# A change to a kernel

A Trainium2 kernel in raw Bass. Each change is traced through the code before it is run; then its result is given, and at the end why.

## The inputs

From the reference program:

~~~python
kernel_name = 'mk_pixart_resid_d2_seqx_r8_7ea5da'
~~~

The reference program's inputs, by name, type and shape:

~~~text
x: float32 [2, 512, 128]
cond_1024: float32 [2, 128]
ctx_1024: float32 [2, 77, 128]
mask_BxS_bf0: bool [2, 512]
mask_BxS2_bf0: bool [2, 77]
L0_xcond_attn1_wq: float32 [128, 1024]
L0_xcond_attn1_wk: float32 [128, 1024]
L0_xcond_attn1_wv: float32 [128, 1024]
L0_xcond_attn1_wo: float32 [1024, 128]
L0_xcond_attn1_bo: float32 [128]
L0_xcond_attn2_wq: float32 [128, 1024]
L0_xcond_attn2_wk: float32 [128, 1024]
L0_xcond_attn2_wv: float32 [128, 1024]
L0_xcond_attn2_wo: float32 [1024, 128]
L0_xcond_attn2_bo: float32 [128]
L0_xcond_ff_w1: float32 [128, 1024]
L0_xcond_ff_b1: float32 [1024]
L0_xcond_ff_w2: float32 [512, 128]
L0_xcond_ff_b2: float32 [128]
L0_xcond_norm1_w: float32 [128, 256]
L0_xcond_norm1_b: float32 [256]
L0_xcond_norm2_w: float32 [128, 256]
L0_xcond_norm2_b: float32 [256]
L0_xcond_norm3_w: float32 [128, 256]
L0_xcond_norm3_b: float32 [256]
L0_ffn_positions: int32 [128]
L0_ffn_theta: float32 [32]
L0_ffn_gamma1: float32 [128]
L0_ffn_gamma2: float32 [128]
L0_ffn_q_w: float32 [128, 1024]
L0_ffn_q_b: float32 [1024]
L0_ffn_k_w: float32 [128, 1024]
L0_ffn_k_b: float32 [1024]
L0_ffn_v_w: float32 [128, 1024]
L0_ffn_v_b: float32 [1024]
L0_ffn_o_w: float32 [1024, 128]
L0_ffn_o_b: float32 [128]
L0_ffn_router_w: float32 [128, 31]
L0_ffn_router_b: float32 [31]
L0_ffn_sh_w1: float32 [128, 128]
L0_ffn_sh_b1: float32 [128]
L0_ffn_sh_w2: float32 [128, 128]
L0_ffn_sh_b2: float32 [128]
L0_ffn_re_w1: float32 [31, 128, 128]
L0_ffn_re_b1: float32 [31, 128]
L0_ffn_re_w2: float32 [31, 128, 128]
L0_ffn_re_b2: float32 [31, 128]
L1_xcond_n1_w: float32 [6, 256, 128]
L1_xcond_n1_b: float32 [6, 256]
L1_xcond_n2_w: float32 [6, 256, 128]
L1_xcond_n2_b: float32 [6, 256]
L1_xcond_n3_w: float32 [6, 256, 128]
L1_xcond_n3_b: float32 [6, 256]
L1_xcond_qkv_w: float32 [6, 384, 128]
L1_xcond_so_w: float32 [6, 128, 128]
L1_xcond_cq_w: float32 [6, 128, 128]
L1_xcond_ck_w: float32 [6, 128, 128]
L1_xcond_cv_w: float32 [6, 128, 128]
L1_xcond_co_w: float32 [6, 128, 128]
L1_xcond_f1_w: float32 [6, 512, 128]
L1_xcond_f1_b: float32 [6, 512]
L1_xcond_f2_w: float32 [6, 128, 512]
L1_xcond_f2_b: float32 [6, 128]
L1_ffn_gate_w: float32 [64, 128]
L1_ffn_gate_bias: float32 [64]
L1_ffn_We_gate: float32 [64, 128, 64]
L1_ffn_We_up: float32 [64, 128, 64]
L1_ffn_We_down: float32 [64, 64, 128]
L1_ffn_Ws_gate: float32 [128, 64]
L1_ffn_Ws_up: float32 [128, 64]
L1_ffn_Ws_down: float32 [64, 128]
~~~

## The kernel

This version passes the check below. Parts that the changes do not touch are left out, as marked.

~~~python
from contextlib import ExitStack
import numpy as np
import concourse.bass as bass
from concourse import mybir
ALU = mybir.AluOpType
ACT = mybir.ActivationFunctionType
AX = mybir.AxisListType
F32 = mybir.dt.float32
BF16 = mybir.dt.bfloat16
I32 = mybir.dt.int32
U8 = mybir.dt.uint8
P = 128
B = 2
S = 512
TB = S // P
T = B * TB
CTX = 77
H = 16
DH = 64
PAIRS = H // 2
LAYERS = 6
HD = 8
EPS = 1e-5
NEG = -1.0e30
# ... lines 25 to 34 left out
R_BO1, R_BO2, R_FB2, R_OB, R_G1, R_G2, R_F2B = range(7)
# ... lines 36 to 41 stand in the diff
TOPK_PAD = 40
# ... lines 43 to 46 left out
class Chain:
    def __init__(self, eng, sem):
        self.eng, self.sem, self.base, self.n = eng, sem, 0, 0
    def step(self, ins):
        ins.then_inc(self.sem, 1)
        self.n += 1
        return ins
    def after(self, ins):
        self.step(ins)
        self.eng.wait_ge(self.sem, self.base + self.n)
# ... lines 57 to 77 left out
def norm_steps(c, dve, m, src, dst, n, rms=False, row=None, apart=None):
# ... lines 79 to 89 left out
    for t in range(n):
        if rms:
            ins = dve.scalar_tensor_tensor(dst(t), src(t), m.rs[:, t:t + 1], row, ALU.mult, ALU.mult)
# ... lines 93 to 96 left out
    for bank in banks:
        last = pe.matmul(m.ps[:, bank, :], lhsT=m.zero[:, 0:P], rhs=m.zero[:], start=False, stop=True)
# ... lines 99 to 104 left out
        def sb(name, shape, dt=F32):
            return ctx.enter_context(nc.sbuf_tensor(name, shape, dt))
# ... lines 107 to 115 left out
        m.sb, m.sem = sb, sem
# ... lines 117 to 126 left out
        m.ident = sb("ident", [P, P])
# ... lines 128 to 132 left out
        m.rows = sb("rows", [P, ROWS, P])
        m.ps = ctx.enter_context(nc.psum_tensor("ps", [P, 8, 512], F32))
# ... lines 135 to 199 left out
    order = m.sem(name + "_order")
# ... lines 201 to 236 left out
    qk_ready, v_ready = sem("qk_ready"), sem("v_ready")
    roped = sem("roped")
    s_done, max_done = sem("s_done"), sem("max_done")
    nm_ready, nm_turned, nmT_ready = sem("nm_ready"), sem("nm_turned"), sem("nmT_ready")
    st_done, exp_done, pv_done = sem("st_done"), sem("exp_done"), sem("pv_done")
    cn_ready, c_turned, cT_ready = sem("cn_ready"), sem("c_turned"), sem("cT_ready")
    out_done, y_added = sem("out_done"), sem("y_added")
    ones_set, order, passed = sem("ones_set"), sem("order"), sem("passed")
# ... lines 245 to 315 left out
            def scores(p, u):
                b, h = units[u]
                d0 = DH * h
                if h == 0:
                    pe.wait_ge(qk_ready, (p * B + b) * 2 + 2)
                for g, tiles in enumerate(groups):
                    i = u * NG + g
                    if i >= 2:
                        pe.wait_ge(max_done, p * U * NG + i - 1)
                    elif u == 0:
                        pe.wait_ge(qk_ready if rope is None else roped, (p + 1) * B * (2 if rope is None else 4))
                    for s, t in enumerate(tiles):
                        n = keys(t)
                        last = pe.matmul(m.ps[:, i % 2, s * NK:s * NK + n],
                                         lhsT=qT[d0:d0 + DH, b, t * P:(t + 1) * P],
                                         rhs=kT[d0:d0 + DH, b, 0:n], start=True, stop=not causal)
                        if causal:
                            last = pe.matmul(m.ps[:, i % 2, n - P:n], lhsT=m.identb[:], rhs=m.maskq[:],
                                             start=False, stop=True)
                    last.then_inc(s_done, 1)
# ... lines 336 to 345 left out
            def scores_T(p, u):
                b, h = units[u]
                d0 = DH * h
                if h == 0:
                    pe.wait_ge(nmT_ready, p * B + b + 1)
                for j, (k0, kn) in enumerate(key_tiles):
                    i = u * KT + j
                    if i >= 2:
                        pe.wait_ge(exp_done, p * U * KT + i - 1)
                    q0 = first_q(j)
                    bank = m.ps[0:kn, 2 + i % 2, q0:S]
                    pe.matmul(bank, lhsT=kT[d0:d0 + DH, b, k0:k0 + kn], rhs=qT[d0:d0 + DH, b, q0:S],
                              start=True, stop=False)
                    last = pe.matmul(bank, lhsT=ones2[:, 0:kn], rhs=nmT[:, b, h, q0:S], start=False,
                                     stop=not causal)
                    if causal:
                        last = pe.matmul(m.ps[0:kn, 2 + i % 2, q0:q0 + P], lhsT=m.identb[:], rhs=m.maskk[:],
                                         start=False, stop=True)
                    last.then_inc(st_done, 1)
            def weigh(p, u):
                b, h = units[u]
                if h == 0:
                    pe.wait_ge(v_ready, p * B + b + 1)
                pe.wait_ge(exp_done, (p * U + u + 1) * KT)
                if u >= 2:
                    pe.wait_ge(cn_ready, p * U + u - 1)
                for t in range(TB):
                    js = [j for j in range(KT) if first_q(j) <= t * P]
                    for j in js:
                        kn = key_tiles[j][1]
                        last = pe.matmul(m.ps[:, 4 + u % 2, t * (DH + 1):(t + 1) * (DH + 1)],
                                         lhsT=prob[0:kn, u % 2, j, t * P:(t + 1) * P],
                                         rhs=v[0:kn, b, j, h, :], start=j == 0, stop=j == js[-1])
                last.then_inc(pv_done, 1)
# ... lines 380 to 427 left out
            def exps(p, u):
                if u >= 2:
                    act.wait_ge(pv_done, p * U + u - 1)
                for j, (k0, kn) in enumerate(key_tiles):
                    q0 = first_q(j)
                    act.wait_ge(st_done, (p * U + u) * KT + j + 1)
                    act.activation(prob[0:kn, u % 2, j, q0:S], m.ps[0:kn, 2 + (u * KT + j) % 2, q0:S], ACT.Exp,
                                   scale=HALF).then_inc(exp_done, 1)
# ... lines 436 to 475 left out
            def row_max(p, u):
                b, h = units[u]
                for g, tiles in enumerate(groups):
                    i = u * NG + g
                    n = keys(tiles[0])
                    dve.wait_ge(s_done, p * U * NG + i + 1)
                    dve.tensor_reduce(nm[:, b, h, tiles[0]:tiles[-1] + 1],
                                      m.ps[:, i % 2, 0:len(tiles) * n].rearrange("p (t k) -> p t k", k=n),
                                      AX.X, ALU.max, negate=True).then_inc(max_done, 1)
# ... lines 485 to 531 left out
    loaded, g_done, a_done, gelu_done, u_ready, f_done, y_added = \
# ... lines 533 to 590 left out
    loaded, order, reduced, done, zeroed, masked = (sem(s) for s in
                                                   ("loaded", "order", "reduced", "done", "zeroed", "masked"))
# ... lines 593 to 653 left out
    loaded, logits_done, l_ready, e_done, order, gates_ready, turned, gT_ready, sel_set, sel_made = \
# ... lines 655 to 724 left out
def experts_b(nc, a, m, gT, gT32, sel):
    sem = lambda s: m.sem("B4_" + s)
    w_loaded, b_loaded, up_done, gb_done, gelu_done, h_ready, down_done = \
        (sem(s) for s in ("w_loaded0", "b_loaded", "up_done", "gb_done", "gelu_done", "h_ready", "down_done"))
    acc_ready, acc_turned, order, closed = sem("acc_ready"), sem("acc_turned"), sem("order"), sem("closed")
# ... lines 730 to 732 left out
    with nc.sbuf_tensor("B4_w", [P, UN, EW], F32) as w, nc.sbuf_tensor("B4_b2", [E_MOE, P], F32) as b2, \
            nc.sbuf_tensor("B4_g", [P, B, S], F32) as g, nc.sbuf_tensor("B4_h", [P, B, S], F32) as h, \
            nc.sbuf_tensor("B4_acc", [P, B, S], F32) as acc, nc.Block() as block:
# ... lines 736 to 779 left out
        def _(dve):
            with dve.Fori(0, E_MOE // UN) as i:
                for k in range(UN):
                    e = i * UN + k
                    for b in range(B):
                        dve.wait_ge(gelu_done, e * B + b + 1)
                        dve.wait_ge(gb_done, e * B + b + 1)
                        dve.tensor_tensor(h[:, b, :], g[:, b, :], m.ps[:, 2 + b, :], ALU.mult).then_inc(h_ready, 1)
# ... lines 788 to 798 left out
def stage_c(nc, a, m):
# ... lines 800 to 805 left out
    with ExitStack() as held:
# ... lines 807 to 828 stand in the diff
        kc = sb("kc", [P, B, H, CTX], BF16)
        cos, sin = sb("cos", [P, S]), sb("sin", [P, S])
        rot = sb("rot", [P, 2, 2, S])
        full = sb("full", [P, 2, S])
# ... lines 833 to 849 stand in the diff
        u = sb("u", [P, 4, S])
        ps = m.ps
        SCALE = 1.0 / float(np.sqrt(np.float32(HD)))
        UNITS = LAYERS * B
        HP = H // 2
# ... lines 855 to 860 stand in the diff
                sp.dma_start(cos[:], a["C_cos"]).then_inc(const_loaded, 16)
# ... lines 862 to 864 left out
                sp.dma_start(mrow[MASK_ROW:MASK_ROW + 1], a["mask_rows"].rearrange("(o b) s -> o b s", o=1))\
                    .then_inc(const_loaded, 16)
                sp.dma_start(mrowc[MASK_ROW:MASK_ROW + 1], a["maskc_rows"].rearrange("(o b) s -> o b s", o=1))\
                    .then_inc(const_loaded, 16)
                def load(part, l):
                    c0, c1 = LOADS[part]
                    sem = (wqkv_loaded, wcross_loaded, wff_loaded)[part]
                    sp.dma_start(w[:, c0:c1], a["C_w"][l][:, c0:c1]).then_inc(sem, 16)
                def stack(n, b, k):
                    kdst = (ks, kc)[k]
                    for i, (p12, p3, stacked) in enumerate(((q_p12[k], q_p3[k], q_stacked[k]),
                                                            (k_p12[k], k_p3[k], k_stacked[k]))):
                        width = NK[k] if i else S
                        for part in range(3):
                            if part < 2:
                                sp.wait_ge(p12, n * 2 + part + 1)
                            else:
                                sp.wait_ge(p3, n + 1)
                            for r, combo in enumerate(COMBOS):
# ... lines 884 to 894 stand in the diff
                        if b == 0 and reload:
# ... lines 896 to 900 left out
                    if b == 1 and reload:
                        sp.wait_ge(out_done[1], n + 1)
                        load(1, l + 1)
                        sp.wait_ge(f2_done, n + 1)
# ... lines 905 to 911 stand in the diff
                    unit(l * B, l, 0)
                    unit(l * B + 1, l, 1)
                unit(UNITS - 2, LAYERS - 1, 0, reload=False)
# ... lines 915 to 926 stand in the diff
                    pool.tensor_tensor(f, rot[:, 1, 0, 0:NK[k]], rot[:, 1, 1, 0:NK[k]], ALU.add)\
                        .then_inc(k_sum[k], 1)
                    pool.wait_ge(k_p12[k], n * 2 + 1)
# ... lines 930 to 939 stand in the diff
                    keys(n, 1)
                keys(0, 0)
                with pool.Fori(0, UNITS - 1) as n:
                    unit(n)
                unit(UNITS - 1, last=True)
            @block.tensor
            def _(pe):
# ... lines 947 to 951 left out
                def project(n, k):
                    if k == 0:
                        pe.wait_ge(wqkv_loaded, (n // B + 1) * 16)
                    else:
                        pe.wait_ge(wcross_loaded, (n // B + 1) * 16)
                        pe.wait_ge(ctx_copied, n + 1)
                    pe.wait_ge(hT_ready[k], n + 1)
                    for i, col in enumerate((QCOL[k], KCOL[k])):
                        source = ctxb[:] if k and i else hT[:]
                        for r in range(2):
                            last = pe.matmul(ps[:, 2 * i + r, 0:source.shape[1]],
                                             lhsT=w[:, col + r * P:col + (r + 1) * P], rhs=source,
                                             start=True, stop=True)
                        last.then_inc(proj_done[k], 1)
                    if k:
                        pe.matmul(ps[0:CTX, 4, 0:P], lhsT=ctxb[:], rhs=w[:, LCV:LCV + P], start=True, stop=True)\
                            .then_inc(v_done[1], 1)
                    else:
                        for t in range(TB):
                            last = pe.matmul(ps[:, 4, t * P:(t + 1) * P], lhsT=hT[:, t * P:(t + 1) * P],
# ... lines 972 to 1023 stand in the diff
# ... lines 1024 to 1026 left out
                def cross_max(n, b, hp):
                    for j in range(2):
                        h = 2 * hp + j
                        pe.wait_ge(max_done[1], n * H + h - 1 + CREDIT)
                        for t in range(TB):
# ... lines 1032 to 1052 stand in the diff
                    if k == 0:
                        pe.wait_ge(wcross_loaded, (n // B + 1) * 16)
                    pe.wait_ge(cT_ready[k], n + 1)
# ... lines 1056 to 1058 left out
                    last.then_inc(out_done[k], 1)
                def rest(n, b):
# ... lines 1061 to 1063 left out
                    stacks_there(n, 1)
# ... lines 1065 to 1080 stand in the diff
                    pe.wait_ge(hT_ready[2], n + 1)
                    for i in range(4):
                        pe.matmul(ps[:, i, :], lhsT=w[:, LF1 + i * P:LF1 + (i + 1) * P], rhs=hT[:],
                                  start=True, stop=True).then_inc(f1_done, 1)
                    for t in range(TB):
                        for i in range(4):
                            if t == 0:
                                pe.wait_ge(gelu_done, n * 4 + i + 1)
                            last = pe.matmul(ps[:, 4, t * P:(t + 1) * P], lhsT=u[:, i, t * P:(t + 1) * P],
                                             rhs=w[:, LF2 + i * P:LF2 + (i + 1) * P], start=i == 0, stop=i == 3)
                    last.then_inc(f2_done, 1)
# ... lines 1092 to 1105 stand in the diff
                    begin(n + 1)
# ... lines 1107 to 1110 left out
                pe.wait_ge(ff_added, UNITS - 1)
                self_attention(UNITS - 1, 1, False)
                rest(UNITS - 1, 1)
            @block.scalar
            def _(act):
                def copy_norm(n, i):
# ... lines 1117 to 1119 left out
                    act.activation(hT[:], ps[:, 7, :], ACT.Identity, bias=m.aff[:, k, 1, bass.ds(b, 1)],
                                   scale=m.aff[:, k, 0, bass.ds(b, 1)]).then_inc(hT_ready[i], 1)
                def split(n, k):
                    for i, (whole, p12) in enumerate(((q_sum[k], q_p12[k]), (k_sum[k], k_p12[k]))):
                        act.wait_ge(whole, n + 1)
                        width = NK[k] if i else S
                        act.activation(parts[:, i, 0, 0:width], full[:, i, 0:width], ACT.Copy).then_inc(p12, 1)
                    for i, (left, p12) in enumerate(((q_rem[k], q_p12[k]), (k_rem[k], k_p12[k]))):
                        act.wait_ge(left, n + 1)
                        width = NK[k] if i else S
                        act.activation(parts[:, i, 1, 0:width], rem[:, i, 0:width], ACT.Copy).then_inc(p12, 1)
# ... lines 1131 to 1137 stand in the diff
                            last = act.activation(va[:, b, t, :, 0:HD],
# ... lines 1139 to 1159 stand in the diff
                def begin(n):
# ... lines 1161 to 1163 left out
                def rest(n, last=False):
                    copy_context(n, 0)
                    copy_norm(n, 1)
# ... lines 1167 to 1179 stand in the diff
                        act.wait_ge(f1_done, n * 4 + i + 1)
# ... lines 1181 to 1189 stand in the diff
                begin(0)
                copy_max(0, 0)
                with act.Fori(0, UNITS - 1) as n:
# ... lines 1193 to 1196 left out
                self_exps(UNITS - 1)
                rest(UNITS - 1, last=True)
            @block.vector
            def _(dve):
                c = Chain(dve, order)
                def norm(n, i):
# ... lines 1203 to 1205 left out
                    dve.sem_inc(xn_ready[i], 1)
                def rotate(n, k):
                    for i in range(2):
                        width = NK[k] if i else S
                        dve.wait_ge(proj_done[k], n * 2 + i + 1)
                        for r, table in enumerate((cos, sin)):
                            dve.tensor_tensor(rot[:, i, r, 0:width], ps[:, 2 * i + r, 0:width], table[:, 0:width],
                                              ALU.mult).then_inc(roped[k], 1)
# ... lines 1214 to 1218 left out
                        .then_inc(q_rem[k], 1)
# ... lines 1220 to 1234 stand in the diff
                    c.after(dve.tensor_copy(nmp[:, :, 0, :], by_tile))
# ... lines 1236 to 1265 stand in the diff
                    dve.wait_ge(out_done[0], n + 1)
# ... lines 1267 to 1269 left out
                    with dve.Fori(0, HP) as hp:
                        for j in range(2):
                            h = 2 * hp + j
                            dve.wait_ge(s_done[1], n * H + h + 1)
                            dve.tensor_reduce(nm[:, h, :], ps[:, j, 0:TB * CTX]
# ... lines 1275 to 1283 stand in the diff
                    norm(n, 2)
                    for t in range(TB):
                        y = m.y[:, b * TB + t, :]
                        c.after(dve.tensor_tensor(y, y, m.rows[:, R_F2B + n // B, :], ALU.add))
# ... lines 1288 to 1301 stand in the diff
                    for t in range(TB):
                        dve_ins = dve.tensor_copy(va[:, b, t, :, HD:HD + 1],
                                                  valid[:, b, t:t + 1].rearrange("p (h o) -> p h o", o=1)
# ... lines 1305 to 1319 stand in the diff
                    norm(n + 1, 0)
# ... lines 1321 to 1323 left out
                    c.loop_end(UNITS - 1)
                self_attention(UNITS - 1, False)
                rest(UNITS - 1)
                c.after(dve.tensor_tensor(m.x[:], m.x[:], m.y[:], ALU.add))
C_STEPS = 3 * 24 + 2 + 2 + 16
def stage_d(nc, a, m):
    norm_block(nc, m, "D0n", first_only=True)
    with nc.sbuf_tensor("D_gT", [P, 2, T * P], BF16) as gT, nc.sbuf_tensor("D_sel", [P, PAIR_D, P], BF16) as sel:
        router_d(nc, a, m, gT, sel)
        experts_d(nc, a, m, gT, sel)
def router_d(nc, a, m, gT, sel):
    sem = lambda s: m.sem("D1_" + s)
    loaded, logits_done, scored, order, w_ready, turned, gT_ready, sel_set, sel_made = \
        (sem(s) for s in ("loaded", "logits_done", "scored", "order", "w_ready", "turned", "gT_ready",
# ... lines 1338 to 1340 left out
    sb = lambda n, sh, dt=F32: nc.sbuf_tensor("D1_" + n, sh, dt)
# ... lines 1342 to 1427 left out
def experts_d(nc, a, m, gT, sel):
# ... lines 1429 to 1431 left out
    w_loaded, gate_done, up_done, wb_done, silu_done, mid_done, h_ready, down_done, acc_ready, acc_turned, order = \
# ... lines 1433 to 1436 left out
    with nc.sbuf_tensor("D2_w", [P, UN, 3, P], F32) as w, nc.sbuf_tensor("D2_ws", [P, 3, P], F32) as ws, \
# ... lines 1438 to 1528 left out
    nb = [i[f"{a}norm{k}_b"] for k in (1, 2, 3)] + [i[f"{c}n{k}_b"][l] for l in range(LAYERS) for k in (1, 2, 3)]
# ... lines 1530 to 1544 left out
    order = (np.arange(H)[:, None] * DH + even_odd).reshape(-1)
# ... lines 1546 to 1574 left out
    row = np.repeat(np.arange(HD), H)
# ... lines 1576 to 1591 left out
~~~

## The check

Each version is built for the chip and then run in the instruction-level simulator with its race detector on. The run must end, and the outputs must be finite and agree with the reference within bounds. A version can fail by a data race, a semaphore race, a deadlock, NaN or inf, wrong values, a read of memory that it has not written, or a refusal by the build. The simulator fills memory that was never written with NaN and refuses most reads of bytes that still belong to an earlier tile.

## Change 1, to the kernel above

~~~diff
--- before.py
+++ after.py
@@ -36,6 +36,9 @@
 ROWS = 6 + LAYERS
 COMBOS = ((0, 0), (1, 0), (0, 1), (2, 0), (1, 1), (0, 2))
 MASK_ROW = 64
+QUAD = 4
+QUADS = H // QUAD
+VW = P // QUAD
 MAX_ROW = 65
 E_MOE = 32
 E_R = 31
@@ -807,22 +810,23 @@
         def sb(name, shape, dt=F32):
             return held.enter_context(nc.sbuf_tensor("C_" + name, shape, dt))
         (zeroed, ones_set, const_loaded, valid_ready, wqkv_loaded, wcross_loaded, wff_loaded,
-         gelu_done, f1_done, f2_done, order, ctx_copied, ff_added, pe_passed, dve_passed) = \
+         gelu_done, f1_done, f2_done, order, ctx_copied, ff_added, pe_passed, dve_passed, rows_ready,
+         rows_stacked, vq_ready, pool_passed) = \
             (m.sem("C_" + n) for n in
              ("zeroed", "ones_set", "const_loaded", "valid_ready", "wqkv_loaded", "wcross_loaded",
              "wff_loaded", "gelu_done", "f1_done", "f2_done", "order", "ctx_copied", "ff_added",
-             "pe_passed", "dve_passed"))
+             "pe_passed", "dve_passed", "rows_ready", "rows_stacked", "vq_ready", "pool_passed"))
         (xn_ready, turned, hT_ready) = \
             ([m.sem(f"C_{n}{i}") for i in range(3)] for n in
              ("xn_ready", "turned", "hT_ready"))
         (proj_done, v_done, v_ready, roped, q_sum, k_sum, q_p12, k_p12, q_rem, k_rem, q_p3, k_p3,
          q_stacked, k_stacked, s_done, max_done, nm_ready, nm_turned, nmT_ready, max_stacked, st_done,
-         exp_done, pv_done, pv_copied, cn_ready, c_turned, cT_ready, out_done) = \
+         exp_done, pv_done, pv_copied, cw_turned, cn_ready, c_turned, cT_ready, out_done) = \
             ([m.sem(f"C_{n}{i}") for i in range(2)] for n in
              ("proj_done", "v_done", "v_ready", "roped", "q_sum", "k_sum", "q_p12", "k_p12", "q_rem",
              "k_rem", "q_p3", "k_p3", "q_stacked", "k_stacked", "s_done", "max_done", "nm_ready",
              "nm_turned", "nmT_ready", "max_stacked", "st_done", "exp_done", "pv_done", "pv_copied",
-             "cn_ready", "c_turned", "cT_ready", "out_done"))
+             "cw_turned", "cn_ready", "c_turned", "cT_ready", "out_done"))
         w = sb("w", [P, LW])
         qs = sb("qs", [P, B, H, S], BF16)
         ks = sb("ks", [P, B, H, S], BF16)
@@ -833,17 +837,21 @@
         rem = sb("rem", [P, 2, S])
         parts = sb("parts", [P, 2, 3, S], BF16)
         va = sb("va", [P, B, TB, H, HD + 1])
-        vc = sb("vc", [CTX, H, HD + 1])
+        vq = sb("vq", [P, TB, QUAD, VW])
+        vc = sb("vc", [P, H, VW])
         valid = sb("valid", [P, B, TB])
         validc = sb("validc", [CTX, B])
         mk, mkc = sb("mk", [P, B, TB], U8), sb("mkc", [CTX, B], U8)
         mrow, mrowc = sb("mrow", [MASK_ROW + 1, B, S], U8), sb("mrowc", [MASK_ROW + 1, B, CTX], U8)
+        qrow = sb("qrow", [96, S], BF16)
+        krow, kcrow = sb("krow", [96, B, S], BF16), sb("kcrow", [96, B, CTX], BF16)
+        no_max = sb("no_max", [2 * H, S], BF16)
         nm = sb("nm", [P, H, TB])
         nmp = sb("nmp", [P, TB, 2, H], BF16)
         nmT = sb("nmT", [2 * H, S], BF16)
-        prob = sb("prob", [P, 2, TB, S])
-        craw = sb("craw", [P, TB, H, HD + 1])
-        rden = sb("rden", [P, TB, H])
+        prob = sb("prob", [P, 2, QUAD, S])
+        cw = sb("cw", [P, QUADS, S])
+        rden = sb("rden", [P, QUADS, TB * QUAD])
         cn, cT = sb("cn", [P, TB, P]), sb("cT", [P, S])
         hT = sb("hT", [P, S])
         ctxb = sb("ctxb", [P, CTX])
@@ -855,6 +863,8 @@
         NK, KT = (S, CTX), (TB, 1)
         QCOL, KCOL, VCOL, OCOL = (LQ, LCQ), (LK, LCK), (LV, LCV), (LSO, LCO)
         CREDIT = 2
+        ZEROED = 6
+        PV_CREDIT = 4
         with nc.Block() as block:
             @block.sync
             def _(sp):
@@ -884,11 +894,11 @@
                                 if combo[i] == part:
                                     dst = (qs, kdst)[i][r * HD:(r + 1) * HD, b, :, 0:width]
                                     sp.dma_start(dst, parts[:, i, part, 0:width]).then_inc(stacked, 16)
+                            if k == 0 and i == 0 and part == 0:
+                                sp.dma_start(qs[MAX_ROW:MAX_ROW + 2, b, :, :], no_max[:]).then_inc(stacked, 16)
                 def stack_max(n, b, k):
                     sp.wait_ge(nmT_ready[k], n + 1)
-                    for part in range(2):
-                        sp.dma_start(qs[MAX_ROW + part:MAX_ROW + part + 1, b, :, :],
-                                     nmT[part * H:(part + 1) * H, :]).then_inc(max_stacked[k], 16)
+                    sp.dma_start(qs[MAX_ROW:MAX_ROW + 2, b, :, :], nmT[:]).then_inc(max_stacked[k], 16)
                 def unit(n, l, b, last=False, reload=True):
                     if not last:
                         stack(n + 1, 1 - b, 0)
@@ -905,7 +915,15 @@
                         load(2, l + 1)
                 for part in range(3):
                     load(part, 0)
-                sp.wait_ge(zeroed, 3)
+                sp.wait_ge(zeroed, ZEROED)
+                sp.wait_ge(rows_ready, 1)
+                rows = slice(MASK_ROW, 96)
+                every = lambda x, width: x.rearrange("p (h s) -> p h s", h=1).broadcast_to([32, H, width])
+                for b in range(B):
+                    sp.dma_start(qs[rows, b, :, :], every(qrow[rows, :], S)).then_inc(rows_stacked, 16)
+                    sp.dma_start(ks[rows, b, :, :], every(krow[rows, b, :], S)).then_inc(rows_stacked, 16)
+                    sp.dma_start(kc[rows, b, :, :], every(kcrow[rows, b, :], CTX)).then_inc(rows_stacked, 16)
+                sp.wait_ge(rows_stacked, 96)
                 stack(0, 0, 0)
                 stack_max(0, 0, 0)
                 with sp.Fori(0, LAYERS - 1) as l:
@@ -915,12 +933,14 @@
                 unit(UNITS - 1, LAYERS - 1, 1, last=True, reload=False)
             @block.gpsimd
             def _(pool):
-                for one in (qs, ks, kc):
+                for one in (qrow, krow, kcrow):
+                    pool.memset(one[MASK_ROW:96], 0.0).then_inc(ones_set, 1)
+                pool.wait_ge(ones_set, 3)
+                for one, count in ((qrow, 1), (krow, 3), (kcrow, 3)):
+                    pool.memset(one[MASK_ROW:MASK_ROW + count], 1.0).then_inc(ones_set, 1)
+                pool.wait_ge(ones_set, 6)
+                for one in (no_max, ks, kc, vq, vc):
                     pool.memset(one[:], 0.0).then_inc(zeroed, 1)
-                pool.wait_ge(zeroed, 3)
-                pool.memset(qs[MASK_ROW:MASK_ROW + 1], 1.0).then_inc(ones_set, 1)
-                pool.memset(ks[MASK_ROW:MASK_ROW + 3], 1.0).then_inc(ones_set, 1)
-                pool.memset(kc[MASK_ROW:MASK_ROW + 3], 1.0).then_inc(ones_set, 1)
                 def keys(n, k):
                     f, r, p = full[:, 1, 0:NK[k]], rem[:, 1, 0:NK[k]], parts[:, 1, :, 0:NK[k]]
                     pool.wait_ge(roped[k], n * 4 + 4)
@@ -930,10 +950,19 @@
                     pool.tensor_tensor(r, f, p[:, 0, :], ALU.subtract).then_inc(k_rem[k], 1)
                     pool.wait_ge(k_p12[k], n * 2 + 2)
                     pool.tensor_tensor(p[:, 2, :], r, p[:, 1, :], ALU.subtract).then_inc(k_p3[k], 1)
+                def quad_values(n, b, q):
+                    for kt in range(TB):
+                        pool.wait_ge(pv_done[0], (n * QUADS + q) * TB + kt - TB + 1 + PV_CREDIT)
+                        pool.tensor_copy(vq[:, kt, :, 0:HD + 1], va[:, b, kt, bass.ds(q * QUAD, QUAD), :])\
+                            .then_inc(vq_ready, 1)
                 def unit(n, last=False):
+                    b = n % B
                     if not last:
                         keys(n + 1, 0)
-                    b = n % B
+                    pool.wait_ge(v_ready[0], n + 1)
+                    pool.sem_inc(pool_passed, 1)
+                    with pool.Fori(0, QUADS) as q:
+                        quad_values(n, b, q)
                     if last:
                         pool.wait_ge(v_done[1], UNITS - 1)
                     pool.tensor_copy(ctxb[:], m.ctxT[:, b, :]).then_inc(ctx_copied, 1)
@@ -972,52 +1001,55 @@
                                              rhs=w[:, LV:LV + P], start=True, stop=True)
                         last.then_inc(v_done[0], 1)
                 def stacks_there(n, k):
-                    pe.wait_ge(q_stacked[k], (n + 1) * 16 * len(COMBOS))
+                    pe.wait_ge(q_stacked[k], (n + 1) * 16 * (len(COMBOS) + 1 - k))
                     pe.wait_ge(k_stacked[k], (n + 1) * 16 * len(COMBOS))
                     pe.wait_ge(roped[k], n * 4 + 4)
                     pe.wait_ge(v_ready[k], n + 1)
                     pe.sem_inc(pe_passed, 1)
-                def scores(n, b, h, j, g):
-                    i = 2 * j + g
-                    pe.wait_ge(max_done[0], (n * H + h - j) * 2 + i - 1 + CREDIT)
+                def scores(n, b, h, g):
+                    pe.wait_ge(max_done[0], (n * H + h) * 2 + g - 1 + CREDIT)
                     for t in (2 * g, 2 * g + 1):
-                        last = pe.matmul(ps[:, 2 * (i % 2) + t % 2, :], lhsT=qs[0:MAX_ROW, b, h, t * P:(t + 1) * P],
-                                         rhs=ks[0:MAX_ROW, b, h, :], start=True, stop=True)
+                        last = pe.matmul(ps[:, t, :], lhsT=qs[:, b, h, t * P:(t + 1) * P], rhs=ks[:, b, h, :],
+                                         start=True, stop=True)
                     last.then_inc(s_done[0], 1)
-                def scores_T(n, b, h, j, kt):
-                    i = 4 * j + kt
-                    pe.wait_ge(exp_done[0], (n * H + h - j) * TB + i - 1 + CREDIT)
-                    pe.matmul(ps[:, 4 + i % 2, :], lhsT=ks[0:MAX_ROW + 2, b, h, kt * P:(kt + 1) * P],
-                              rhs=qs[0:MAX_ROW + 2, b, h, :],
-                              start=True, stop=True).then_inc(st_done[0], 1)
-                def weigh(n, b, h, j, t):
-                    if t == 0:
-                        pe.wait_ge(exp_done[0], (n * H + h + 1) * TB + CREDIT)
-                        pe.wait_ge(pv_copied[0], n * H + h - 1 + CREDIT)
+                def scores_T(n, b, q, kt, j):
+                    i = kt * QUAD + j
+                    pe.wait_ge(exp_done[0], (n * QUADS + q) * TB * QUAD + i - 1 + CREDIT)
+                    pe.matmul(ps[:, 4 + j % 2, :], lhsT=ks[:, b, q * QUAD + j, kt * P:(kt + 1) * P],
+                              rhs=qs[:, b, q * QUAD + j, :], start=True, stop=True).then_inc(st_done[0], 1)
+                def weigh(n, q, kt):
+                    slot = (n * QUADS + q) * TB + kt
+                    pe.wait_ge(exp_done[0], (slot + 1) * QUAD + CREDIT)
+                    pe.wait_ge(vq_ready, slot + 1)
+                    if kt == 0:
+                        pe.wait_ge(pv_copied[0], n * QUADS + q - 1 + CREDIT)
+                    for j in range(QUAD):
+                        last = pe.matmul(ps[j * VW:(j + 1) * VW, 6, :], lhsT=vq[:, kt, j, :],
+                                         rhs=prob[:, kt % 2, j, :], start=kt == 0, stop=kt == TB - 1)
+                    last.then_inc(pv_done[0], 1)
+                def quad(n, b, nb, nxt, q, first=False):
                     for kt in range(TB):
-                        last = pe.matmul(ps[:, 6 + j, t * (HD + 1):(t + 1) * (HD + 1)],
-                                         lhsT=prob[:, j, kt, t * P:(t + 1) * P], rhs=va[:, b, kt, h, :],
-                                         start=kt == 0, stop=kt == TB - 1)
-                    if t == TB - 1:
-                        last.then_inc(pv_done[0], 1)
-                def heads(n, b, nb, nxt, hp, first=False):
-                    for j in range(2):
-                        h = 2 * hp + j
-                        for q in range(TB):
-                            scores_T(n, b, h, j, q)
-                            if nxt and q % 2 == 0:
-                                scores(n + 1, nb, h, j, q // 2)
-                            if not (first and j == 0):
-                                weigh(n, b, h - 1, 1 - j, q)
+                        scores_T(n, b, q, kt, 0)
+                        if nxt:
+                            scores(n + 1, nb, q * QUAD + kt, 0)
+                        scores_T(n, b, q, kt, 1)
+                        if kt:
+                            weigh(n, q, kt - 1)
+                        elif not first:
+                            weigh(n, q - 1, TB - 1)
+                        scores_T(n, b, q, kt, 2)
+                        if nxt:
+                            scores(n + 1, nb, q * QUAD + kt, 1)
+                        scores_T(n, b, q, kt, 3)
                 def self_attention(n, b, nxt):
-                    pe.wait_ge(max_stacked[0], (n + 1) * 32)
+                    pe.wait_ge(max_stacked[0], (n + 1) * 16)
                     nb = (n + 1) % B
-                    heads(n, b, nb, nxt, 0, first=True)
                     pe.sem_inc(pe_passed, 1)
-                    with pe.Fori(1, HP) as hp:
-                        heads(n, b, nb, nxt, hp)
-                    for t in range(TB):
-                        weigh(n, b, H - 1, 1, t)
+                    quad(n, b, nb, nxt, 0, first=True)
+                    pe.sem_inc(pe_passed, 1)
+                    with pe.Fori(1, QUADS) as q:
+                        quad(n, b, nb, nxt, q)
+                    weigh(n, QUADS - 1, TB - 1)
                 def turn_max(n, k):
                     pe.wait_ge(nm_ready[k], n + 1)
                     out = ps[0:2 * H, 5, :].bitcast(BF16)
@@ -1032,21 +1064,27 @@
                             last = pe.matmul(ps[:, j, t * CTX:(t + 1) * CTX], lhsT=qs[0:MAX_ROW, b, h, t * P:(t + 1) * P],
                                              rhs=kc[0:MAX_ROW, b, h, :], start=True, stop=True)
                         last.then_inc(s_done[1], 1)
-                def cross_T(n, b, h, j):
-                    pe.wait_ge(exp_done[1], n * H + h - 1 + CREDIT)
-                    pe.matmul(ps[0:CTX, 2 + j, :], lhsT=kc[0:MAX_ROW + 2, b, h, :],
-                              rhs=qs[0:MAX_ROW + 2, b, h, :],
-                              start=True, stop=True).then_inc(st_done[1], 1)
-                def cross_weigh(n, b, h, j):
-                    pe.wait_ge(exp_done[1], n * H + h + 1 + CREDIT)
-                    pe.wait_ge(pv_copied[1], n * H + h - 1 + CREDIT)
-                    for t in range(TB):
-                        last = pe.matmul(ps[:, 6 + j, t * (HD + 1):(t + 1) * (HD + 1)],
-                                         lhsT=prob[0:CTX, j, 0, t * P:(t + 1) * P], rhs=vc[:, h, :],
-                                         start=True, stop=True)
+                def cross_T(n, b, i):
+                    pe.wait_ge(exp_done[1], n * HP + i - 1 + CREDIT)
+                    for j in range(2):
+                        last = pe.matmul(ps[0:CTX, 2 * (i % 2) + j, :], lhsT=kc[:, b, 2 * i + j, :],
+                                         rhs=qs[:, b, 2 * i + j, :], start=True, stop=True)
+                    last.then_inc(st_done[1], 1)
+                def cross_weigh(n, q):
+                    pe.wait_ge(exp_done[1], n * HP + 2 * q + 2 + CREDIT)
+                    pe.wait_ge(pv_copied[1], n * QUADS + q - 1 + CREDIT)
+                    for j in range(QUAD):
+                        last = pe.matmul(ps[j * VW:(j + 1) * VW, 6 + q % 2, :], lhsT=vc[:, q * QUAD + j, :],
+                                         rhs=prob[:, q % 2, j, :], start=True, stop=True)
                     last.then_inc(pv_done[1], 1)
                 def output(n, k):
-                    pe.wait_ge(cn_ready[k], n + 1)
+                    for q in range(QUADS):
+                        pe.wait_ge(pv_copied[k], n * QUADS + q + 1 + CREDIT)
+                        for t in range(TB):
+                            last = pe.transpose(ps[:, q, t * P:(t + 1) * P], cw[:, q, t * P:(t + 1) * P],
+                                                m.ident[:])
+                        last.then_inc(cw_turned[k], 1)
+                    pe.wait_ge(cn_ready[k], (n + 1) * QUADS)
                     for t in range(TB):
                         last = pe.transpose(ps[:, 4, t * P:(t + 1) * P], cn[:, t, :], m.ident[:])
                     last.then_inc(c_turned[k], 1)
@@ -1065,16 +1103,12 @@
                     with pe.Fori(0, HP) as hp:
                         cross_max(n, b, hp)
                     turn_max(n, 1)
-                    pe.wait_ge(max_stacked[1], (n + 1) * 32)
-                    cross_T(n, b, 0, 0)
-                    cross_T(n, b, 1, 1)
-                    cross_weigh(n, b, 0, 0)
-                    with pe.Fori(1, HP) as hp:
-                        cross_T(n, b, 2 * hp, 0)
-                        cross_weigh(n, b, 2 * hp - 1, 1)
-                        cross_T(n, b, 2 * hp + 1, 1)
-                        cross_weigh(n, b, 2 * hp, 0)
-                    cross_weigh(n, b, H - 1, 1)
+                    pe.wait_ge(max_stacked[1], (n + 1) * 16)
+                    for i in range(HP):
+                        cross_T(n, b, i)
+                        if i >= 2 and i % 2 == 0:
+                            cross_weigh(n, i // 2 - 1)
+                    cross_weigh(n, QUADS - 1)
                     output(n, 1)
                     turn_norm(n, 2)
                     pe.wait_ge(wff_loaded, (n // B + 1) * 16)
@@ -1092,14 +1126,15 @@
                 def begin(n):
                     turn_norm(n, 0)
                     project(n, 0)
-                pe.wait_ge(ones_set, 3)
+                pe.wait_ge(zeroed, ZEROED)
+                pe.wait_ge(rows_stacked, 96)
                 pe.wait_ge(valid_ready, 4)
                 begin(0)
                 stacks_there(0, 0)
                 with pe.Fori(0, HP) as hp:
                     for j in range(2):
-                        scores(0, 0, 2 * hp + j, j, 0)
-                        scores(0, 0, 2 * hp + j, j, 1)
+                        scores(0, 0, 2 * hp + j, 0)
+                        scores(0, 0, 2 * hp + j, 1)
                 turn_max(0, 0)
                 with pe.Fori(0, UNITS - 1) as n:
                     b = n % B
@@ -1131,7 +1166,7 @@
                 def values(n, b, k):
                     act.wait_ge(v_done[k], n + 1)
                     if k:
-                        last = act.activation(vc[:, :, 0:HD], ps[0:CTX, 4, 0:P].rearrange("p (h d) -> p h d", d=HD),
+                        last = act.activation(vc[0:CTX, :, 0:HD], ps[0:CTX, 4, 0:P].rearrange("p (h d) -> p h d", d=HD),
                                               ACT.Copy, scale=validc[:, bass.ds(b, 1)])
                     else:
                         for t in range(TB):
@@ -1139,21 +1174,23 @@
                                                   ps[:, 4, t * P:(t + 1) * P].rearrange("p (h d) -> p h d", d=HD),
                                                   ACT.Copy, scale=valid[:, b, t:t + 1])
                     if k:
-                        last = act.activation(vc[:, :, HD:HD + 1], validc[:, bass.ds(b, 1)]
+                        last = act.activation(vc[0:CTX, :, HD:HD + 1], validc[:, bass.ds(b, 1)]
                                               .rearrange("p (h o) -> p h o", o=1).broadcast_to([CTX, H, 1]), ACT.Copy)
                     last.then_inc(v_ready[k], 1)
                 def copy_max(n, k, last=False):
                     act.wait_ge(nm_turned[k], n + 1)
                     if k == 1:
-                        act.wait_ge(max_stacked[0], UNITS * 32 if last else (n + 2) * 32)
+                        act.wait_ge(max_stacked[0], UNITS * 16 if last else (n + 2) * 16)
                     act.activation(nmT[:], ps[0:2 * H, 5, :].bitcast(BF16)[:, 0:S], ACT.Copy)\
                         .then_inc(nmT_ready[k], 1)
-                def exps(n, h, j):
-                    act.wait_ge(pv_done[0], n * H + h - 1 + CREDIT)
+                def exps(n, q):
                     for kt in range(TB):
-                        act.wait_ge(st_done[0], (n * H + h) * TB + kt + 1)
-                        act.activation(prob[:, j, kt, :], ps[:, 4 + kt % 2, :], ACT.Exp, scale=SCALE)\
-                            .then_inc(exp_done[0], 1)
+                        slot = (n * QUADS + q) * TB + kt
+                        act.wait_ge(pv_done[0], slot - 1 + PV_CREDIT)
+                        for j in range(QUAD):
+                            act.wait_ge(st_done[0], slot * QUAD + j + 1)
+                            act.activation(prob[:, kt % 2, j, :], ps[:, 4 + j % 2, :], ACT.Exp, scale=SCALE)\
+                                .then_inc(exp_done[0], 1)
                 def copy_context(n, k):
                     act.wait_ge(c_turned[k], n + 1)
                     act.activation(cT[:], ps[:, 4, :], ACT.Copy).then_inc(cT_ready[k], 1)
@@ -1167,13 +1204,14 @@
                     values(n, n % B, 1)
                     split(n, 1)
                     copy_max(n, 1, last)
-                    with act.Fori(0, HP) as hp:
-                        for j in range(2):
-                            h = 2 * hp + j
-                            act.wait_ge(pv_done[1], n * H + h - 1 + CREDIT)
-                            act.wait_ge(st_done[1], n * H + h + 1)
-                            act.activation(prob[0:CTX, j, 0, :], ps[0:CTX, 2 + j, :], ACT.Exp, scale=SCALE)\
-                                .then_inc(exp_done[1], 1)
+                    for i in range(HP):
+                        q, pair = i // 2, i % 2
+                        if pair == 0:
+                            act.wait_ge(pv_done[1], n * QUADS + q - 1 + CREDIT)
+                        act.wait_ge(st_done[1], n * HP + i + 1)
+                        act.activation(prob[0:CTX, q % 2, 2 * pair:2 * pair + 2, :],
+                                       ps[0:CTX, 2 * pair:2 * pair + 2, :], ACT.Exp, scale=SCALE)\
+                            .then_inc(exp_done[1], 1)
                     copy_context(n, 1)
                     copy_norm(n, 2)
                     for i in range(4):
@@ -1181,9 +1219,8 @@
                         act.activation(u[:, i, :], ps[:, i, :], ACT.Gelu, bias=w[:, LB1 + i:LB1 + i + 1])\
                             .then_inc(gelu_done, 1)
                 def self_exps(n):
-                    with act.Fori(0, HP) as hp:
-                        for j in range(2):
-                            exps(n, 2 * hp + j, j)
+                    with act.Fori(0, QUADS) as q:
+                        exps(n, q)
                 for k in range(2):
                     act.sem_inc(exp_done[k], CREDIT)
                 act.wait_ge(valid_ready, 4)
@@ -1220,15 +1257,16 @@
                     dve.wait_ge(q_p12[k], n * 2 + 2)
                     dve.tensor_tensor(parts[:, 0, 2, :], rem[:, 0, :], parts[:, 0, 1, :], ALU.subtract)\
                         .then_inc(q_p3[k], 1)
-                def row_max(n, h, j, g):
-                    i = 2 * j + g
+                def row_max(n, h, g):
                     dve.wait_ge(s_done[0], (n * H + h) * 2 + g + 1)
-                    dve.tensor_reduce(nm[:, h, 2 * g:2 * g + 2], ps[:, 2 * (i % 2):2 * (i % 2) + 2, :],
+                    dve.tensor_reduce(nm[:, h, 2 * g:2 * g + 2], ps[:, 2 * g:2 * g + 2, :],
                                       AX.X, ALU.max, negate=True).then_inc(max_done[0], 1)
-                def copy_products(n, h, j, k):
-                    dve.wait_ge(pv_done[k], n * H + h + 1 + CREDIT)
-                    dve.tensor_copy(craw[:, :, h, :], ps[:, 6 + j, 0:TB * (HD + 1)]
-                                    .rearrange("p (t d) -> p t d", d=HD + 1)).then_inc(pv_copied[k], 1)
+                def copy_sums(n, q, k):
+                    if k == 0:
+                        dve.wait_ge(pv_done[0], (n * QUADS + q + 1) * TB + PV_CREDIT)
+                    else:
+                        dve.wait_ge(pv_done[1], n * QUADS + q + 1 + CREDIT)
+                    dve.tensor_copy(cw[:, q, :], ps[:, 6 + (q % 2 if k else 0), :]).then_inc(pv_copied[k], 1)
                 def split_max(n, k):
                     dve.wait_ge(max_done[k], (n + 1) * H * (2 if k == 0 else 1) + CREDIT)
                     by_tile = nm[:].rearrange("p h t -> p t h")
@@ -1236,30 +1274,34 @@
                     dve.tensor_tensor(nmp[:, :, 1, :], by_tile, nmp[:, :, 0, :], ALU.subtract)\
                         .then_inc(nm_ready[k], 1)
                 def normalise(n, k):
-                    dve.wait_ge(pv_copied[k], (n + 1) * H + CREDIT)
-                    c.after(dve.reciprocal(rden[:], craw[:, :, :, HD]))
-                    dve.tensor_tensor(cn[:].rearrange("p t (h d) -> p t h d", d=HD), craw[:, :, :, 0:HD],
-                                      rden[:].rearrange("p t (h o) -> p t h o", o=1)
-                                      .broadcast_to([P, TB, H, HD]), ALU.mult).then_inc(cn_ready[k], 1)
+                    by_head = lambda q: ps[:, q, :].rearrange("p (t j d) -> p t j d", t=TB, j=QUAD)
+                    dve.wait_ge(cw_turned[k], (n + 1) * QUADS)
+                    c.after(dve.reciprocal(rden[:], ps[:, 0:QUADS, :].rearrange("p q (i d) -> p q i d", d=VW)
+                                           [:, :, :, HD]))
+                    for q in range(QUADS):
+                        dve.tensor_tensor(cn[:, :, q * QUAD * HD:(q + 1) * QUAD * HD]
+                                          .rearrange("p t (j d) -> p t j d", d=HD), by_head(q)[:, :, :, 0:HD],
+                                          rden[:, q, :].rearrange("p (t j o) -> p t j o", t=TB, o=1)
+                                          .broadcast_to([P, TB, QUAD, HD]), ALU.mult).then_inc(cn_ready[k], 1)
                 def add_bank(bank, b):
                     for t in range(TB):
                         y = m.y[:, b * TB + t, :]
                         c.after(dve.tensor_tensor(y, y, ps[:, bank, t * P:(t + 1) * P], ALU.add))
-                def heads(n, nxt, hp, first=False):
-                    for j in range(2):
-                        h = 2 * hp + j
+                def quad(n, nxt, q, first=False):
+                    for kt in range(TB):
                         if nxt:
-                            row_max(n + 1, h, j, 0)
-                            row_max(n + 1, h, j, 1)
-                        if not (first and j == 0):
-                            copy_products(n, h - 1, 1 - j, 0)
+                            row_max(n + 1, q * QUAD + kt, 0)
+                        if kt == 0 and not first:
+                            copy_sums(n, q - 1, 0)
+                        if nxt:
+                            row_max(n + 1, q * QUAD + kt, 1)
                 def self_attention(n, nxt):
-                    heads(n, nxt, 0, first=True)
-                    with dve.Fori(1, HP) as hp:
-                        heads(n, nxt, hp)
+                    quad(n, nxt, 0, first=True)
+                    with dve.Fori(1, QUADS) as q:
+                        quad(n, nxt, q)
                     if nxt:
                         split_max(n + 1, 0)
-                    copy_products(n, H - 1, 1, 0)
+                    copy_sums(n, QUADS - 1, 0)
                 def rest(n):
                     b = n % B
                     normalise(n, 0)
@@ -1275,9 +1317,8 @@
                                               .rearrange("p (t k) -> p t k", k=CTX), AX.X, ALU.max, negate=True)\
                                 .then_inc(max_done[1], 1)
                     split_max(n, 1)
-                    with dve.Fori(0, HP) as hp:
-                        for j in range(2):
-                            copy_products(n, 2 * hp + j, j, 1)
+                    for q in range(QUADS):
+                        copy_sums(n, q, 1)
                     normalise(n, 1)
                     dve.wait_ge(out_done[1], n + 1)
                     add_bank(5, b)
@@ -1288,14 +1329,13 @@
                     dve.wait_ge(f2_done, n + 1)
                     add_bank(4, b)
                     dve.sem_inc(ff_added, 1)
-                dve.wait_ge(zeroed, 3)
-                dve.wait_ge(ones_set, 3)
+                dve.memset(qs[:], 0.0).then_inc(zeroed, 1)
+                dve.wait_ge(ones_set, 6)
                 dve.wait_ge(const_loaded, 96)
                 row = slice(MASK_ROW, MASK_ROW + 1)
-                for b in range(B):
-                    for one, source, width in ((ks, mrow, S), (kc, mrowc, CTX)):
-                        c.step(dve.tensor_scalar(one[row, b, :, :], source[row, b:b + 1, :]
-                                                 .broadcast_to([1, H, width]), NEG, None, ALU.mult))
+                c.step(dve.tensor_scalar(krow[row], mrow[row], NEG, None, ALU.mult))
+                c.after(dve.tensor_scalar(kcrow[row], mrowc[row], NEG, None, ALU.mult))
+                dve.sem_inc(rows_ready, 1)
                 c.after(dve.tensor_scalar(valid[:], mk[:], -1.0, 1.0, ALU.mult, ALU.add))
                 c.after(dve.tensor_scalar(validc[:], mkc[:], -1.0, 1.0, ALU.mult, ALU.add))
                 for b in range(B):
@@ -1305,15 +1345,17 @@
                                                   .broadcast_to([P, H, 1]))
                         c.after(dve_ins)
                 dve.sem_inc(valid_ready, 4)
-                for sems in (max_done, pv_copied, pv_done):
+                for sems in (max_done, pv_copied):
                     for k in range(2):
                         dve.sem_inc(sems[k], CREDIT)
+                dve.sem_inc(pv_done[0], PV_CREDIT)
+                dve.sem_inc(pv_done[1], CREDIT)
                 norm(0, 0)
                 rotate(0, 0)
                 with dve.Fori(0, HP) as hp:
                     for j in range(2):
-                        row_max(0, 2 * hp + j, j, 0)
-                        row_max(0, 2 * hp + j, j, 1)
+                        row_max(0, 2 * hp + j, 0)
+                        row_max(0, 2 * hp + j, 1)
                 split_max(0, 0)
                 with dve.Fori(0, UNITS - 1) as n:
                     c.loop(n, C_STEPS)
~~~

### Trace

1. Hunks in order.
 - Constants: `QUAD`=4, `QUADS`=4, `VW`=32.
 - Semaphores: `rows_ready`, `rows_stacked`, `vq_ready`, `pool_passed`, `cw_turned`.
 - Buffers: `vq`, a wider `vc`, `qrow`, `krow`, `kcrow`, `no_max`, `prob` [P,2,QUAD,S], `cw` for `craw`, new `rden`.
 - sync: a `no_max` DMA in `stack`, one DMA in `stack_max`, six row DMAs.
 - gpsimd: row memsets, `zeroed`, `quad_values` into `vq`.
 - tensor: K=128 scores; `weigh` into bank 6 by column tiles; cross pairs in banks 0 to 3; `cw` transposes into banks 0 to 3.
 - scalar: `exps` per quad slot; cross exps over two banks.
 - vector: `copy_sums`, `normalise` from PSUM, `quad`, set-up, credits.

2. Set-up. The pool gives `ones_set` 3 zero memsets, waits for 3, then gives 3 more. Vector waits for 6, writes `krow[row]` with `c.step` and `kcrow[row]` with `c.after`, then raises `rows_ready`. `zeroed` gets 5 from the pool and 1 from vector's `qs` memset, which is `ZEROED`=6. The sync engine waits for both, issues 2×3 DMAs of 16 = 96 and waits for 96; the tensor engine waits for 96 too. Closed by `pe.wait_ge(rows_stacked, 96)`.

3. Does K=128 add garbage? `ks` row 64 is the mask, 65 and 66 are ones, 67 to 127 zero; `qs` row 64 is one, 67 to 127 zero. Rows 65 and 66 of `qs` must be zero for `scores` and hold the negated maxima for `scores_T`. The `no_max` DMA clears them in `stack(n+1, ..., 0)` and counts on `q_stacked[0]`: 7 DMAs, which agrees with `len(COMBOS) + 1 - k`. `stack_max` follows `nmT_ready`, which follows every reduction of those scores. [2,16,512] from [32,512] keeps partition-major order, part 0 then part 1. One DMA gives 16, and every `max_stacked` wait now uses 16. Closes.

4. `prob` slots. Slot s uses `kt % 2`, so weigh s-2 must be done. `exps` waits for `slot - 1 + 4`; after weighs 0..s-2 the value is 4+s-1 = s+3. Equal.

5. `vq`. `quad_values` waits for slot-4+1+4 = slot+1; after weigh slot-4 the value is 4+slot-3 = slot+1. Equal. For the first slot the value 4 from the credit meets 1. `weigh` waits for `vq_ready` slot+1. Columns 9 to 31 are zero from the memset, covered by `zeroed`. Source `va` is covered by `v_ready[0]`. The pool does `keys(n + 1, 0)` before blocking on `pv_done`, so the stacks of n+1 can finish and no cycle appears.

6. `weigh` output: `ps[j * VW:(j + 1) * VW, 6, :]`, M=32, start partitions 0, 32, 64, 96. The Trainium skill's PSUM page says a first matmul clears only its bank in the quadrants it writes, so four open groups in four quadrants of bank 6 do not disturb each other. Legal and numerically right.

7. Who frees bank 6 between quads? The guard is `if kt == 0: pe.wait_ge(pv_copied[0], n * QUADS + q - 1 + CREDIT)`. With CREDIT=2 this is 4n+q+1. `pv_copied[0]` starts at 2, and after the copies of quads 0..q-1 of unit n it stands at 4n+q+2. The wait thus needs only copies through quad q-2. For n=0, q=1 it waits for 2, which the credit alone meets; for q=2 it waits for 3, the copy of quad 0 only. A distance of two fits two banks, as the old `6 + j` had. Now self-attention uses one: `weigh` writes bank 6 always and `copy_sums` reads `ps[:, 6 + (q % 2 if k else 0), :]`, bank 6 for k=0.

8. Could another edge order `copy_sums(n, q-1, 0)` before `weigh(n, q, 0)`? On the tensor engine `weigh(n, q, 0)` is issued in quad q at kt=1, after `scores_T(..., 0)`, `scores(n + 1, 4q+1, 0)` and `scores_T(..., 1)`.
 - `scores` with item s=2(4q+1) (offset by the unit) waits for s+1, so s-1 reductions, through item s-2 = (4q, g=0).
 - Vector's order in quad q is `row_max(4q, 0)`, `copy_sums(q - 1)`, `row_max(4q, 1)`. The reduction awaited stands before the copy. The score that waits for (4q, 1) is `scores(4q+1, 1)`, issued after the weigh.
 - `exp_done` comes from scalar, which waits for `st_done` and `pv_done`, neither raised by the copy.
 - `vq_ready` comes from the pool, which waits for `pv_done` only.
 - In the last unit `nxt` is False and there are no scores at all.
 Nothing orders the copy's read before the overwrite. The write is four start=True matmuls over the same bytes, same bank and, together, all four quadrants. The PSUM page makes a tensor write beside a vector read of one bank × quadrant a collision.

9. Cross side: `6 + q % 2` has two banks, and the waits `n * QUADS + q - 1 + CREDIT` fit it. `prob[:, q % 2, j, :]` partitions 77 to 127 hold finite self-attention exps, multiplied by zero rows of `vc`. Cross exps wait for `st_done[1]` n*8+i+1, and bank pairs alternate with a two-deep `exp_done` guard. Closes.

10. `output` writes banks 0 to 3, last read by `row_max(n+1, ...)`. Its `pv_copied` wait for q=0 does not cover the last reductions. The loop's lines 1107 to 1110 are left out; scalar's `copy_max(n, 1)` needs `max_stacked[0]` of n+1, so `turn_max(n+1, 0)` with its `nm_ready` wait must come before the tensor engine's cross maximum, and `rest` takes no flag for the last unit, which places it before `rest`. That wait follows all reductions. Probably closed.

11. `normalise`: `cw_turned` gets 4 per unit; the layout (t, j, d) with d=8 as denominator matches the transposes; each tensor_tensor has one PSUM input. `cn_ready` gets 4 and is awaited as `(n + 1) * QUADS`. `cw` is rewritten for k=1 only after the k=0 `cw_turned` wait. One chained step per call, as before, so `C_STEPS` holds.

12. Space: growth is about 14 KiB per partition; the total cannot be formed, but the printed large buffers leave room below 208 KiB. No operand was found illegal.

13. Ranking: the only fault found is bank 6, reached first in unit 0 at quad 1. On time the copy may well finish while four exps run, so values could come out right, but no semaphore orders it. The forecast is a data race between `copy_sums` of quad q-1 and `weigh` of quad q.

Verdict before the run: it fails with a data race (chance of passing: 9 in 100).

### Result

The version failed with a data race.

~~~text
PsumBankConflict: PSUM bank conflict (core 0): PE WRITE(ps) and the earlier DVE READ(ps) both use PSUM bank 6, partitions 0-31, and nothing orders them: the earlier instruction is DVE instruction #1279 and engine PE is only synchronized with DVE instructions through #1278.
Prior Instruction I-6269 : DVE TensorCopy out=[dt.float32@C_cw_set:R[DVE_tmp_6274][[2048, 128], [1, 512]]] in=[dt.float32@ps_set+3072:[[4096, 128], [1, 512]]]  update:S[C_pv_copied0]++1
Current Instruction I-4120 :  PE Matmult wait:S[C_pv_copied0]>=R[PE_tmp_4117] out=[dt.float32@ps_set+3072:[[4096, 32], [1, 512]]] in=[dt.float32@C_prob_set:[[4096, 128], [1, 512]], dt.float32@C_vq_set:[[512, 128], [1, 32]]] start_tensor_calc=True stop_tensor_calc=False tile_size=(128, 32) tile_position=(0, 0) 
~~~

## Trying a fix

Steps 7 and 8 found it: `PE WRITE(ps)` is the first matmul of `weigh`, `DVE READ(ps)` is `copy_sums`, both in bank 6. DVE instruction #1279 is the copy left out by `- 1`. With one bank, the wait must count it.

~~~diff
--- before.py
+++ after.py
@@ -1023,5 +1023,5 @@
                     pe.wait_ge(vq_ready, slot + 1)
                     if kt == 0:
-                        pe.wait_ge(pv_copied[0], n * QUADS + q - 1 + CREDIT)
+                        pe.wait_ge(pv_copied[0], n * QUADS + q + CREDIT)
                     for j in range(QUAD):
                         last = pe.matmul(ps[j * VW:(j + 1) * VW, 6, :], lhsT=vq[:, kt, j, :],
~~~

The wait becomes 4n+q+2, exactly the count after quad q-1's copy. The new risk is a cycle, but that copy needs only `weigh(n, q - 1, TB - 1)` and `row_max(n + 1, 4q, 0)`, whose producers stand earlier on the tensor engine. The cross waits keep distance two for two banks. A hidden fault remains possible, chiefly `output` overwriting banks 0 to 3, which rests on left-out lines that likely order `turn_max` first. Chance of passing: 82 in 100.

The patched version passed the check.

The pass confirms that the wait for quad q-1's copy ends the reported conflict without a deadlock; the patched version was not run on a chip. The patch cures the fault with no more order than one bank needs. The order that `output` needs on banks 0 to 3 rests in part on left-out lines. The cross waits need no mending.

## Why change 1 failed

The rule that decides: a reused bank may be overwritten only when a wait, a chain of waits, a drain or a barrier orders its last read before the write. Here no other chain does so, and the count in the wait left out the copy of quad q-1. Before the change the same distance of two was right, because `6 + j` gave successive heads two banks.

A chip is exposed too: the Trainium skill's PSUM page says a TensorE write and a VectorE read of one bank × quadrant at once raise an error and mostly give wrong read data.

The trace in hindsight. The forecast was right, and for the reported cause. Step 7 decided it by the count for the single bank 6; step 8 then ruled out other orderings through `max_done`, `exp_done` and `vq_ready`. Both recount correctly, as do the `PV_CREDIT` sums of steps 4 and 5.

Step 10 rested partly on left-out lines for the place of `turn_max(n + 1, 0)`, and said so. Step 12 formed no space total; the version built, which settles that doubt. The patched version's pass, with one line changed, shows no second fault in the simulator for the set-up, the `vq` slots, the cross side or `normalise`.

To carry over. When a change reduces a rotating pair of buffers, such as PSUM banks, to one, recompute each guard's count: a wait that allows two outstanding products must drop to one, unless something else orders the last read before the overwrite. Test the wait with the credit at the first reuse.
